# A change to a kernel

A Trainium2 kernel in raw Bass. Each change is traced through the code before it is run; then its result is given, and at the end why.

## The inputs

From the reference program:

~~~python
kernel_name = 'mk_rec_standalone_d1_rec_r8_79e6eb'
_drawn_inputs = setup_inputs
def setup_inputs(seed: int=0):
    np.random.seed(seed)
    _w = jnp.asarray
    def _rec_inputs():
        import jax
        import jax.numpy as jnp
        _rk = jax.random.key(seed)
        r_x = jax.random.randint(jax.random.fold_in(_rk, 1), (1024, 32), 0, 1000, jnp.int32)
        return r_x
    r_x = _rec_inputs()
    def _L0_rec_setup():
        import jax, jax.numpy as jnp
        import numpy as np
        F = 32
        V = 1000
        D = 64
        B = 1024
        P = F * (F - 1) // 2
        IN = F * D + P
        H1, H2, OUT = (1024, 512, 1000)
        key = jax.random.key(seed)
        ks = jax.random.split(key, 8)
        x = jax.random.randint(ks[0], (B, F), 0, V)
        emb_tables = jax.random.normal(ks[1], (F, V, D), dtype=jnp.float32) * 0.05
        W1 = jax.random.normal(ks[2], (IN, H1), dtype=jnp.float32) * (1.0 / np.sqrt(IN))
        b1 = jnp.zeros((H1,), dtype=jnp.float32)
        W2 = jax.random.normal(ks[3], (H1, H2), dtype=jnp.float32) * (1.0 / np.sqrt(H1))
        b2 = jnp.zeros((H2,), dtype=jnp.float32)
        W3 = jax.random.normal(ks[4], (H2, OUT), dtype=jnp.float32) * (1.0 / np.sqrt(H2))
        b3 = jnp.zeros((OUT,), dtype=jnp.float32)
        return {'x': x, 'emb_tables': emb_tables, 'W1': W1, 'b1': b1, 'W2': W2, 'b2': b2, 'W3': W3, 'b3': b3}
    _L0_rec_all = _L0_rec_setup()
    _L0_rec_in = {k: v for k, v in _L0_rec_all.items() if k in ('emb_tables', 'W1', 'b1', 'W2', 'b2', 'W3', 'b3')}
    del _L0_rec_all
    return {'r_x': r_x, 'L0_rec_emb_tables': _L0_rec_in['emb_tables'], 'L0_rec_W1': _L0_rec_in['W1'], 'L0_rec_b1': _L0_rec_in['b1'], 'L0_rec_W2': _L0_rec_in['W2'], 'L0_rec_b2': _L0_rec_in['b2'], 'L0_rec_W3': _L0_rec_in['W3'], 'L0_rec_b3': _L0_rec_in['b3']}
def setup_inputs(seed=0):
    import zlib
    import numpy as np
    out = dict(_drawn_inputs(seed))
    spreads = {'L0_rec_b1': (0.0, 0.384), 'L0_rec_b2': (0.0, 0.312), 'L0_rec_b3': (0.0, 0.1)}
    factors = {'L0_rec_emb_tables': 5.513, 'L0_rec_W1': 5.502}
    for name, (base, spread) in spreads.items():
        noise = np.random.default_rng([zlib.crc32(name.encode()), seed]).standard_normal(out[name].shape)
        drawn = base * np.exp(spread * noise) if base else spread * noise
        out[name] = jnp.asarray(drawn.astype(out[name].dtype))
    for name, factor in factors.items():
        out[name] = (out[name] * factor).astype(out[name].dtype)
    return out
~~~

## The kernel

This version passes the check below. Parts that the changes do not touch are left out, as marked.

~~~python
import concourse.bass as bass
from concourse import mybir
from contextlib import ExitStack
P = 128
B, F, V, D = 1024, 32, 1000, 64
H1, H2, OUT = 1024, 512, 1000
NB = 256
BLOCKS = B // NB
BT = NB // P
KT = F * D // P
GT = 14
LOOKED_UP = ((12, 13, 14, 15),) + ((14, 15),) * (BLOCKS - 1)
GATHERED = tuple((KT - len(tiles)) // 2 for tiles in LOOKED_UP)
VC = 8
HOTS = 2
QB = NB // 4
GROUPS = QB // 16
CROSS = 4
OP = 1024
OT = OP // 8
RAWS = 4
RING = 4
XRING = 16
AHEAD = 3
LOADS_AHEAD = 6
def schedule():
    def emb(n, *tiles):
        for k in tiles:
            yield ("emb", n, k)
    def l2(n, k):
        yield ("l2", n, k)
        if k % 2 == 1:
            yield ("h2", n, k // 2)
    def l3(n, k):
        if n >= 0:
            yield ("l3", n, k)
            yield ("out", n, k)
    def first_block():
        yield ("ones", 0, 0)
        yield ("ones", 0, 1)
        for k in range(4):
            yield ("look", 0, 12 + k)
            yield ("tr", 0, k)
            if k < 3:
                yield ("ones", 0, 2 * k + 2)
            yield from emb(0, 12 + k)
            if k < 3:
                yield ("ones", 0, 2 * k + 3)
            yield from emb(0, k)
        yield ("tr", 0, 4)
        yield from emb(0, 4, 6)
        yield ("tr", 0, 5)
        yield from emb(0, 5)
    def later_block(n):
        yield from emb(n, 14, 0)
        yield ("tr", n, 1)
        yield from emb(n, 1)
        yield ("ones", n, 2)
        yield from l2(n - 1, 0)
        yield ("tr", n, 2)
        yield ("ones", n, 3)
        yield from emb(n, 2)
        yield from l2(n - 1, 1)
        yield ("look", n, 15)
        yield from emb(n, 3)
        yield from l2(n - 1, 2)
        yield ("tr", n, 3)
        yield from emb(n, 4)
        yield from l2(n - 1, 3)
        yield ("tr", n, 4)
        yield from emb(n, 15)
        yield from l3(n - 1, 0)
        yield ("tr", n, 5)
        yield from emb(n, 5)
        yield from l3(n - 1, 1)
        yield ("tr", n, 6)
        yield from emb(n, 6, 7)
    def products(n):
        more = n + 1 < BLOCKS
# ... lines 80 to 99 left out
        for k in range(CROSS):
            yield ("pair", n, k)
        yield ("h1", n)
        yield from l3(n - 1, 3)
    yield from first_block()
    for n in range(BLOCKS):
        if n > 0:
            yield from later_block(n)
# ... lines 108 to 112 left out
def gathers_before_period(n):
    return sum(8 * pairs for pairs in GATHERED[:n]) + 8 + 3 * (n - 1)
def recsys_kernel(nc, x, xt, tables, w1, w2, b2, w3, b3, ident_in, out):
    fp32, fp32r, i32 = mybir.dt.float32, mybir.dt.float32r, mybir.dt.int32
    ALU = mybir.AluOpType
    ACT = mybir.ActivationFunctionType
    ITEMS = list(schedule())
    STEPS = [item for item in ITEMS if item[0] in ("emb", "pair", "l2", "l3", "look")]
    STEP = {item: u for u, item in enumerate(STEPS)}
    SLOTS = [item for item in ITEMS if item[0] in ("tr", "look")]
    SLOT = {item: i for i, item in enumerate(SLOTS)}
    TR = {item: i for i, item in enumerate(item for item in ITEMS if item[0] == "tr")}
    LOOK = {item: i for i, item in enumerate(item for item in ITEMS if item[0] == "look")}
    LOOKED = list(LOOK)
    OUTS = [item for item in ITEMS if item[0] == "out"]
    def used_after(*item):
        return STEP[item] + 1
    def grams_before(*item):
        return sum(o[0] == "gram" for o in ITEMS[:ITEMS.index(item)])
    def slots_before(item):
        return sum(ITEMS.index(slot) < ITEMS.index(item) for slot in SLOTS)
    def outs_before(item):
        return sum(ITEMS.index(o) < ITEMS.index(item) for o in OUTS)
    gd = nc.dram_tensor("gram_scratch", [4 * F, F, QB], fp32, kind="Internal").ap()
    ctx = ExitStack()
    with ctx:
        def sb(name, shape, dt):
            return ctx.enter_context(nc.sbuf_tensor(name, shape, dt))
        def pb(name, shape, dt):
            return ctx.enter_context(nc.psum_tensor(name, shape, dt))
        def sem(name):
            return ctx.enter_context(nc.semaphore(name))
        xi = sb("xi", [P, BLOCKS * BT, F], i32)
        offs = sb("offs", [P, BLOCKS * BT, F], i32)
        idx = sb("idx", [P, BLOCKS * BT, F], i32)
        ident = sb("ident", [P, P], fp32)
        b2s = sb("b2s", [P, H2 // P], fp32)
        b3s = sb("b3s", [OT, OP // OT], fp32)
        warm = sb("warm", [OT, 1], fp32)
        vali = sb("vali", [P, VC], i32)
        vals = sb("vals", [P, VC], fp32)
        xb = sb("xb", [P, 2, 2, NB], i32)
        hot = sb("hot", [P, HOTS, VC, NB], fp32r)
        gap = sb("gap", [P, 256], i32)
        emb = sb("emb", [P, 2, GT, BT, 2 * D], fp32)
# ... lines 158 to 160 left out
        dg = sb("dg", [P, F, QB], fp32)
# ... lines 162 to 164 left out
        h1hi = sb("h1hi", [P, H1 // P, NB], fp32r)
        h1lo = sb("h1lo", [P, H1 // P, NB], fp32r)
        h2f = sb("h2f", [P, H2 // P, NB], fp32)
        h2hi = sb("h2hi", [P, H2 // P, NB], fp32r)
        h2lo = sb("h2lo", [P, H2 // P, NB], fp32r)
        res = sb("res", [OT, 2, 2 * NB], fp32)
        wraw = sb("wraw", [P, RAWS, H1], fp32)
        wsplit = sb("wsplit", [P, RING, 2 * H1], fp32r)
        h1p = pb("h1p", [P, 4, 512], fp32)
        misc = pb("misc", [P, 4, 512], fp32)
        l2p = misc[:, 2:4, :]
        s_const = sem("s_const")
        s_x = sem("s_x")
        s_offs = sem("s_offs")
        s_idx = sem("s_idx")
        s_vali = sem("s_vali")
# ... lines 181 to 188 left out
        s_used = sem("s_used")
        s_t = sem("s_t")
        s_xlo = sem("s_xlo")
        s_xhi = sem("s_xhi")
        s_ztr = sem("s_ztr")
        s_lookhi = sem("s_lookhi")
        s_zlook = sem("s_zlook")
        s_gram = sem("s_gram")
        s_dga = sem("s_dga")
        s_dgv = sem("s_dgv")
        s_gdw = sem("s_gdw")
        s_gc = sem("s_gc")
        s_gcones = sem("s_gcones")
        s_gchi = sem("s_gchi")
        s_gclo = sem("s_gclo")
        s_h1hi = sem("s_h1hi")
        s_h1lo = sem("s_h1lo")
        s_h2f = sem("s_h2f")
        s_h2hi = sem("s_h2hi")
        s_h2lo = sem("s_h2lo")
        s_sig = sem("s_sig")
        s_out = [sem(f"s_out{j}") for j in range(2)]
        block = ctx.enter_context(nc.Block())
        def width(kind):
            return OP if kind == "l3" else H1
        def whi(slot, w=H1):
            return wsplit[:, slot, 0:w]
        def wlo(slot, w=H1):
            return wsplit[:, slot, H1:H1 + w]
        def table_part(slot, half):
            return wsplit[:, slot, :].rearrange("p (g h d) -> p g h d", h=2, d=D)[:, :, half, :]
        def table_raw(u):
            return wraw[:, u % RAWS, :].rearrange("p (g d) -> p g d", d=D)
        def chunk_in_dram(kind, n, k):
            if kind == "emb":
                return w1[k]
            if kind == "pair":
                return w1[KT + k]
            return w2[k] if kind == "l2" else w3[k]
        def two_tiles(m):
            return slice(2 * m, 2 * m + 2)
        def bank_of(*item):
            return misc[:, SLOT[item] % 2, :].rearrange("p (k b) -> p k b", k=2)
        def by_quad(n, m, odd, t):
            half = bank_of("tr", n, m)[D * odd:D * (odd + 1), :, P * t:P * (t + 1)]
            return half.rearrange("d k (c q) -> d c q k", c=4)
        def z_of(m, odd, t):
            at = KT * odd + 2 * m
            return z[D * t:D * (t + 1), :, :, at:at + 2].rearrange("d q c k -> d c q k")
        def quads(half, t):
            return half[:, P * t:P * (t + 1)].rearrange("d (c q) -> d c q", c=4)
        def z_of_tile(k, odd, t):
            return z[D * t:D * (t + 1), :, :, KT * odd + k].rearrange("d q c -> d c q")
        def gram_diagonal(g, c):
            banks = misc[F * c:F * (c + 1), 2 * (g % 2):2 * (g % 2) + 2, :]
            return banks.rearrange("p t (q j) -> p j t q", q=8)[:, F * (c % 2):F * (c % 2 + 1), :, :]
        def dg_of(g, c):
            return dg[F * c:F * (c + 1), :, :].rearrange("p j (t q) -> p j t q", t=BT)[:, :, :, 8 * g:8 * g + 8]
        @block.sync
        def _(sp):
            def load(u):
                if u >= len(STEPS):
                    return
                kind, n, k = STEPS[u]
                if u >= RAWS:
                    sp.wait_ge(s_wlo, u - RAWS + 1)
                if kind == "look":
                    src = bass.AP(tensor=tables.tensor, offset=2 * k * V * D,
                                  ap=[[VC * D, P], [V * D, 2], [1, VC * D]])
                    sp.dma_start(wraw[:, u % RAWS, :].rearrange("p (f e) -> p f e", f=2),
                                 src).then_inc(s_raw[u % RAWS], 16)
                else:
                    sp.dma_start(wraw[:, u % RAWS, 0:width(kind)],
                                 chunk_in_dram(kind, n, k)).then_inc(s_raw[u % RAWS], 16)
            def load_x(i):
                if i >= len(LOOKED):
                    return
                _, n, k = LOOKED[i]
                if i >= 2:
                    sp.wait_ge(s_hot, 2 * (i - 1))
                src = bass.AP(tensor=xt.tensor, offset=2 * k * B + n * NB, ap=[[0, P], [B, 2], [1, NB]])
                sp.dma_start(xb[:, i % 2, :, :], src).then_inc(s_xb[i % 2], 16)
            sp.dma_start(xi[:], x).then_inc(s_x, 16)
            load_x(0)
            load(0)
            load(1)
            sp.dma_start(ident[:], ident_in).then_inc(s_const, 16)
            load_x(1)
            load(2)
            sp.dma_start(b2s[:], b2).then_inc(s_const, 16)
            sp.dma_start(b3s[:], b3).then_inc(s_const, 16)
            for u in range(3, LOADS_AHEAD):
                load(u)
            for kind, n, *k in ITEMS:
# ... lines 283 to 286 left out
                if kind == "gram":
                    if n > 0:
                        sp.wait_ge(s_gc, 128 * n)
                    sp.wait_ge(s_dga, GROUPS * (n + 1))
                    sp.wait_ge(s_dgv, GROUPS * (n + 1))
                    sp.dma_start(gd, dg[:]).then_inc(s_gdw, 16)
                if kind == "move":
                    sp.wait_ge(s_gdw, 16 * (n + 1))
                    if n > 0:
                        sp.wait_ge(s_gclo, n)
                    else:
                        sp.wait_ge(s_gcones, 1)
                    for kk in range(4):
                        for first, rows in ((0, 16), (16, F - 17)):
# ... lines 301 to 303 left out
                            sp.dma_start(gc[at:at + rows, :, :, :].rearrange("i c s q -> i c (s q)"),
                                         src).then_inc(s_gc, 16)
                if kind == "out":
                    j = k[0]
                    sp.wait_ge(s_sig, 4 * n + j + 1)
                    sp.dma_start(out.rearrange("(s p) b -> p s b", p=OT)[:, 2 * j:2 * j + 2, n * NB:(n + 1) * NB],
                                 res[:, j % 2, :].rearrange("p (s b) -> p s b", s=2)).then_inc(s_out[j % 2], 16)
            for j in range(2):
                sp.wait_ge(s_out[j], 32 * BLOCKS)
        @block.gpsimd
        def _(pool):
            nc.gpsimd.iota(offs[:], [[0, BLOCKS * BT], [V, F]], base=0, channel_multiplier=0).then_inc(s_offs, 1)
            nc.gpsimd.iota(vali[:], [[1, VC]], base=0, channel_multiplier=VC).then_inc(s_vali, 1)
            pool.wait_ge(s_vali, 1)
# ... lines 318 to 341 left out
        def _(act):
            def weight_hi(u):
                if u >= len(STEPS):
                    return
                w = width(STEPS[u][0])
                act.wait_ge(s_raw[u % RAWS], 16 * (u // RAWS + 1))
                if u >= RING:
                    act.wait_ge(s_used, u - RING + 1)
                if STEPS[u][0] == "look":
                    nc.scalar.copy(table_part(u % RING, 0), table_raw(u)).then_inc(s_whi, 1)
                else:
                    nc.scalar.copy(whi(u % RING, w), wraw[:, u % RAWS, 0:w]).then_inc(s_whi, 1)
            def transposed_hi(n, m):
                act.wait_ge(s_t, TR["tr", n, m] + 1)
                nc.scalar.copy(xhi[:, two_tiles(m), :], bank_of("tr", n, m)).then_inc(s_xhi, 1)
            def transposed_by_quad(n, m):
                act.wait_ge(s_xlo, SLOT["tr", n, m] + 1)
                for odd in range(2):
                    for t in range(BT):
                        last = nc.scalar.copy(z_of(m, odd, t), by_quad(n, m, odd, t))
                last.then_inc(s_ztr, 1)
            def looked_up_hi(n, k):
                act.wait_ge(s_used, used_after("look", n, k))
                read = bank_of("look", n, k)
                for f in range(2):
                    nc.scalar.copy(xhi[D * f:D * (f + 1), k, :], read[0:D, f, :])
                nc.scalar.copy(xlo[0:D, k, :], read[D:P, 0, :]).then_inc(s_lookhi, 1)
            def gram_copies(n):
                for g in range(GROUPS):
                    act.wait_ge(s_gram, GROUPS * n + g + 1)
                    for c in range(2):
                        last = nc.scalar.copy(dg_of(g, c), gram_diagonal(g, c))
                    last.then_inc(s_dga, 1)
            def pairs_hi(n):
                act.wait_ge(s_gc, 128 * (n + 1))
                if n > 0:
                    act.wait_ge(s_used, used_after("pair", n - 1, CROSS - 1))
                nc.scalar.copy(gchi[:].rearrange("p s (t c q) -> p (s t) c q", t=BT, c=4),
                               gc[:].rearrange("p c s (t q) -> p (s t) c q", t=BT)).then_inc(s_gchi, 1)
            def h1_out(n):
                act.wait_ge(s_used, used_after("pair", n, CROSS - 1))
                for j in range(4):
                    nc.scalar.activation(h1hi[:, 2 * j:2 * j + 2, :], h1p[:, j, :].rearrange("p (i b) -> p i b", i=2),
                                         ACT.Relu).then_inc(s_h1hi, 1)
            def h2_out(n, bank):
                act.wait_ge(s_used, used_after("l2", n, 2 * bank + 1))
                if n > 0:
                    act.wait_ge(s_h2lo, 2 * n)
                for i in range(2):
                    j = 2 * bank + i
                    nc.scalar.activation(h2f[:, j, :], l2p[:, bank, NB * i:NB * (i + 1)], ACT.Relu,
                                         bias=b2s[:, j:j + 1]).then_inc(s_h2f, 1)
            def outputs(n, j):
                act.wait_ge(s_used, used_after("l3", n, j))
                if 2 * n + j // 2 > 0:
                    act.wait_ge(s_out[j % 2], 16 * (2 * n + j // 2))
                for i in range(2):
                    last = nc.scalar.activation(res[:, j % 2, NB * i:NB * (i + 1)],
                                                l2p[0:OT, j % 2, NB * i:NB * (i + 1)], ACT.Sigmoid,
                                                bias=b3s[:, 2 * j + i:2 * j + i + 1])
                last.then_inc(s_sig, 1)
            for u in range(AHEAD):
                weight_hi(u)
            act.wait_ge(s_const, 48)
            nc.scalar.activation(warm[:], b3s[:, 0:1], ACT.Sigmoid)
            to_quads = None
            for kind, n, *k in ITEMS:
                if (kind, n, *k) in STEP:
# ... lines 410 to 418 left out
                if kind == "gram":
                    if n > 0:
                        act.wait_ge(s_gdw, 16 * n)
                    gram_copies(n)
                if kind == "pairs":
                    pairs_hi(n)
                if kind == "h1":
                    h1_out(n)
                if kind == "h2":
                    h2_out(n, k[0])
                if kind == "out":
                    outputs(n, k[0])
        @block.vector
        def _(dve):
            dve.wait_ge(s_x, 16)
            dve.wait_ge(s_offs, 1)
            nc.vector.tensor_tensor(idx[:, 0:BT, :], xi[:, 0:BT, :], offs[:, 0:BT, :], ALU.add).then_inc(s_idx, 1)
            nc.vector.tensor_tensor(idx[:, BT:, :], xi[:, BT:, :], offs[:, BT:, :], ALU.add).then_inc(s_idx, 1)
            def weight_lo(u):
                if u >= len(STEPS):
# ... lines 439 to 451 left out
            def transposed_lo(n, m):
                dve.wait_ge(s_xhi, TR["tr", n, m] + 1)
                nc.vector.tensor_tensor(xlo[:, two_tiles(m), :], bank_of("tr", n, m),
                                        xhi[:, two_tiles(m), :].bitcast(fp32), ALU.subtract).then_inc(s_xlo, 1)
# ... lines 456 to 465 left out
            def gram_copies(n):
                for g in range(GROUPS):
                    dve.wait_ge(s_gram, GROUPS * n + g + 1)
                    for c in range(2, 4):
                        last = nc.vector.tensor_copy(dg_of(g, c), gram_diagonal(g, c))
                    last.then_inc(s_dgv, 1)
            def pairs_lo(n):
                dve.wait_ge(s_gchi, n + 1)
                nc.vector.tensor_tensor(gclo[:].rearrange("p s (t c q) -> p (s t) c q", t=BT, c=4),
                                        gc[:].rearrange("p c s (t q) -> p (s t) c q", t=BT),
                                        gchi[:].bitcast(fp32).rearrange("p s (t c q) -> p (s t) c q", t=BT, c=4),
                                        ALU.subtract).then_inc(s_gclo, 1)
            def split(full, hi, lo, j, full_at, hi_sem, hi_at, lo_sem):
                two = slice(2 * j, 2 * j + 2)
                dve.wait_ge(*full_at)
                nc.vector.tensor_copy(hi[:, two, :], full[:, two, :]).then_inc(hi_sem, 1)
                dve.wait_ge(hi_sem, hi_at)
                nc.vector.tensor_tensor(lo[:, two, :], full[:, two, :], hi[:, two, :].bitcast(fp32),
                                        ALU.subtract).then_inc(lo_sem, 1)
            def h1_split(n):
                if n > 0:
                    dve.wait_ge(s_used, used_after("l2", n - 1, 3))
                for j in range(4):
                    dve.wait_ge(s_h1hi, 4 * n + j + 1)
                    two = slice(2 * j, 2 * j + 2)
                    nc.vector.scalar_tensor_tensor(h1lo[:, two, :], h1p[:, j, :].rearrange("p (i b) -> p i b", i=2), 0.0,
                                                   h1hi[:, two, :].bitcast(fp32), ALU.max,
                                                   ALU.subtract).then_inc(s_h1lo, 1)
            def h2_split(n, j):
                if n > 0:
                    dve.wait_ge(s_used, used_after("l3", n - 1, 3))
                split(h2f, h2hi, h2lo, j, (s_h2f, 4 * n + 2 * j + 2), s_h2hi, 2 * n + j + 1, s_h2lo)
            def compare(h):
                i, f = divmod(h, 2)
                dve.wait_ge(s_xb[i % 2], 16 * (i // 2 + 1))
                if h >= HOTS:
                    dve.wait_ge(s_used, used_after(*LOOKED[(h - HOTS) // 2]))
                for c in range(VC):
                    last = nc.vector.tensor_scalar(hot[:, h % HOTS, c, :], xb[:, i % 2, f, :],
                                                   vals[:, c:c + 1], None, ALU.is_equal)
                last.then_inc(s_hot, 1)
# ... lines 507 to 512 left out
            for kind, n, *k in ITEMS:
# ... lines 514 to 521 left out
                if (kind, n, *k) == ("tr", 0, 4):
                    nc.vector.memset(gc[:], 1.0).then_inc(s_gcones, 1)
                if kind == "gram":
                    if n > 0:
                        dve.wait_ge(s_gdw, 16 * n)
                    gram_copies(n)
                if kind == "pairs":
                    pairs_lo(n)
                if kind == "h1":
                    h1_split(n)
                if kind == "h2":
                    h2_split(n, k[0])
        @block.tensor
        def _(pe):
            def three(dst, slot, cols, hi, lo, start, stop):
                nc.tensor.matmul(dst, whi(slot)[:, cols], hi, start=start, stop=False, skip_group_check=True)
                nc.tensor.matmul(dst, whi(slot)[:, cols], lo, start=False, stop=False, skip_group_check=True)
                return nc.tensor.matmul(dst, wlo(slot)[:, cols], hi, start=False, stop=stop,
                                        skip_group_check=True)
            def slot_free(i, n):
                if i >= 2:
                    pe.wait_ge(*((s_ztr, TR[SLOTS[i - 2]] + 1) if SLOTS[i - 2] in TR else
                                 (s_zlook, LOOK[SLOTS[i - 2]] + 1)))
                if n > 0 and i < slots_before(("gram", n - 1)) + 2:
                    pe.wait_ge(s_dga, GROUPS * n)
                    pe.wait_ge(s_dgv, GROUPS * n)
            def transposes(n, m):
                i = SLOT["tr", n, m]
                if (n, m) == (0, 0):
                    pe.wait_ge(s_const, 48)
                pe.wait_ge(s_emb[n % 2][m], 128 * sum(("tr", b, m) in TR for b in range(n % 2, n + 1, 2)))
                slot_free(i, n)
                for k in range(2):
                    for t in range(BT):
                        last = nc.tensor.transpose(misc[:, i % 2, NB * k + P * t:NB * k + P * (t + 1)],
                                                   emb[:, n % 2, 2 * m + k, t, :], ident[:])
                last.then_inc(s_t, 1)
            def look_up(n, k, slot):
                i, a = SLOT["look", n, k], LOOK["look", n, k]
                slot_free(i, n)
                for f in range(2):
                    pe.wait_ge(s_hot, 2 * a + f + 1)
                    for c in range(VC):
                        last = nc.tensor.matmul(misc[:, i % 2, NB * f:NB * (f + 1)],
                                                wsplit[:, slot, P * (VC * f + c):P * (VC * f + c + 1)],
                                                hot[:, (2 * a + f) % HOTS, c, :], start=(f, c) == (0, 0),
                                                stop=c == VC - 1, skip_group_check=True)
                return last
            def gram(n):
                before = SLOTS[:slots_before(("gram", n))]
                pe.wait_ge(s_ztr, sum(slot in TR for slot in before))
                pe.wait_ge(s_zlook, sum(slot in LOOK for slot in before))
                if n > 0:
                    pe.wait_ge(s_sig, outs_before(("gram", n)))
                for g in range(GROUPS):
                    if g >= 2:
                        pe.wait_ge(s_dga, GROUPS * n + g - 1)
                        pe.wait_ge(s_dgv, GROUPS * n + g - 1)
                    for q in range(8):
                        for h in range(2):
                            for t in range(BT):
                                zq = z[D * t:D * (t + 1), 8 * g + q, 2 * h:2 * h + 2, :].rearrange("d c f -> d (c f)")
                                last = nc.tensor.matmul(misc[D * h:D * (h + 1), 2 * (g % 2) + t, D * q:D * (q + 1)],
                                                        zq, zq, start=True, stop=True)
                    last.then_inc(s_gram, 1)
            def layer1(kind, n, k, slot):
                if kind == "emb":
                    if k in LOOKED_UP[n]:
                        pe.wait_ge(s_xlo, SLOT["look", n, k] + 1)
                    else:
                        pe.wait_ge(s_xlo, SLOT["tr", n, k // 2] + 1)
                    hi, lo = xhi[:, k, :], xlo[:, k, :]
                else:
                    pe.wait_ge(s_gclo, n + 1)
                    hi, lo = gchi[:, k, :], gclo[:, k, :]
                first, final = (kind, k) == ("emb", LOOKED_UP[n][0]), (kind, k) == ("pair", CROSS - 1)
                for j in range(H1 // P):
                    if first and n > 0 and j % 2 == 0:
                        pe.wait_ge(s_h1lo, 4 * (n - 1) + j // 2 + 1)
                    last = three(h1p[:, j // 2, NB * (j % 2):NB * (j % 2 + 1)], slot,
                                 slice(P * j, P * (j + 1)), hi, lo, first and j % 2 == 0, final)
                return last
            def layer2(n, k, slot):
                bank, half = k // 2, k % 2
                if k == 0:
                    if n > 0:
                        pe.wait_ge(s_sig, 4 * n)
                    pe.wait_ge(s_dga, GROUPS * grams_before("l2", n, k))
                    pe.wait_ge(s_dgv, GROUPS * grams_before("l2", n, k))
                for c in range(4):
                    if bank == 0 and c % 2 == 0:
                        pe.wait_ge(s_h1lo, 4 * n + 2 * half + c // 2 + 1)
                    for i in range(2):
                        last = three(l2p[:, bank, NB * i:NB * (i + 1)], slot,
                                     slice(2 * P * c + P * i, 2 * P * c + P * (i + 1)),
                                     h1hi[:, 4 * half + c, :], h1lo[:, 4 * half + c, :],
                                     (half, c, i) == (0, 0, 0), (half, c) == (1, 3))
                return last
            def layer3(n, k, slot):
                if k == 0:
                    pe.wait_ge(s_h2lo, 2 * n + 1)
                if k >= 2:
                    pe.wait_ge(s_sig, 4 * n + k - 1)
                    pe.wait_ge(s_dga, GROUPS * grams_before("l3", n, k))
                    pe.wait_ge(s_dgv, GROUPS * grams_before("l3", n, k))
                for c in range(H2 // P):
                    if (k, c) == (0, 2):
                        pe.wait_ge(s_h2lo, 2 * n + 2)
                    for i in range(2):
                        last = three(l2p[0:OT, k % 2, NB * i:NB * (i + 1)], slot,
                                     slice(2 * OT * c + OT * i, 2 * OT * c + OT * (i + 1)),
                                     h2hi[:, c, :], h2lo[:, c, :], (c, i) == (0, 0), c == 3)
                return last
            for kind, n, *k in ITEMS:
                if kind == "tr":
                    transposes(n, k[0])
                if kind == "gram":
                    gram(n)
                if (kind, n, *k) in STEP:
                    u = STEP[kind, n, k[0]]
                    pe.wait_ge(s_wlo, u + 1)
                    if kind in ("emb", "pair"):
                        last = layer1(kind, n, k[0], u % RING)
# ... lines 645 to 653 left out
    rows = np.full((CROSS, P), -1)
# ... lines 655 to 662 left out
def kernel(r_x, L0_rec_emb_tables, L0_rec_W1, L0_rec_b1, L0_rec_W2, L0_rec_b2, L0_rec_W3, L0_rec_b3):
# ... lines 664 to 668 left out
    rows = pair_rows()
    w_pair = np.zeros((CROSS * P, H1), w1_in.dtype)
    w_pair[rows.ravel() >= 0] = w1_in[rows[rows >= 0]]
    w_pair[F - 1] = np.asarray(L0_rec_b1)
    w1 = np.concatenate([w1_in[:F * D], w_pair]).reshape(KT + CROSS, P, H1)
    w2 = np.asarray(L0_rec_W2).reshape(2, 4, P, 2, 2 * P).transpose(3, 0, 2, 1, 4).reshape(4, P, 8 * P)
    w3_in = np.asarray(L0_rec_W3)
    w3 = np.concatenate([w3_in, np.zeros((H2, OP - OUT), w3_in.dtype)], axis=1).reshape(4, P, 4, 2 * OT).transpose(2, 1, 0, 3).reshape(4, P, 8 * OT)
    arrays = {
        "x": np.asarray(r_x).reshape(BLOCKS * BT, P, F).transpose(1, 0, 2),
        "xt": np.asarray(r_x).T,
        "tables": np.concatenate([np.asarray(L0_rec_emb_tables).reshape(F * V, D), np.zeros((VC * P - V, D), np.float32)]),
        "w1": w1,
        "w2": w2,
        "b2": np.asarray(L0_rec_b2).reshape(H2 // P, P).T,
        "w3": w3,
        "b3": np.concatenate([np.asarray(L0_rec_b3), np.zeros(OP - OUT, np.float32)]).reshape(OP // OT, OT).T,
        "ident": np.eye(P, dtype=np.float32),
    }
    nc = bacc.Bacc("TRN2", target_bir_lowering=False, num_devices=1)
    args = [nc.dram_tensor(k + "_dram", v.shape, mb.dt.from_np(v.dtype), kind="ExternalInput").ap()
            for k, v in arrays.items()]
    out = nc.dram_tensor("out_dram", (OP, B), mb.dt.float32, kind="ExternalOutput").ap()
    recsys_kernel(nc, *args, out)
    r = run_bass_kernel_spmd(nc, [{k + "_dram": np.ascontiguousarray(v) for k, v in arrays.items()}], core_ids=[0])
    return np.ascontiguousarray(np.asarray(r.results[0]["out_dram"])[:OUT].T)
~~~

## The check

Each version is built for the chip and then run in the instruction-level simulator with its race detector on. The run must end, and the outputs must be finite and agree with the reference within bounds. A version can fail by a data race, a semaphore race, a deadlock, NaN or inf, wrong values, a read of memory that it has not written, or a refusal by the build. The simulator fills memory that was never written with NaN and refuses most reads of bytes that still belong to an earlier tile.

## Change 1, to the kernel above

~~~diff
--- before.py
+++ after.py
@@ -16,8 +16,7 @@
 QB = NB // 4
 GROUPS = QB // 16
 CROSS = 4
-OP = 1024
-OT = OP // 8
+HO = OUT // 2
 RAWS = 4
 RING = 4
 XRING = 16
@@ -34,7 +33,8 @@
     def l3(n, k):
         if n >= 0:
             yield ("l3", n, k)
-            yield ("out", n, k)
+            if k % 2 == 1:
+                yield ("out", n, k // 2)
     def first_block():
         yield ("ones", 0, 0)
         yield ("ones", 0, 1)
@@ -52,9 +52,14 @@
         yield ("tr", 0, 5)
         yield from emb(0, 5)
     def later_block(n):
-        yield from emb(n, 14, 0)
+        yield from emb(n, 14)
+        yield ("th", n - 1, 0)
+        yield ("th", n - 1, 1)
+        yield from emb(n, 0)
+        yield ("th", n - 1, 2)
         yield ("tr", n, 1)
         yield from emb(n, 1)
+        yield ("th", n - 1, 3)
         yield ("ones", n, 2)
         yield from l2(n - 1, 0)
         yield ("tr", n, 2)
@@ -100,7 +105,13 @@
         for k in range(CROSS):
             yield ("pair", n, k)
         yield ("h1", n)
+        if not more:
+            yield ("th", n, 0)
+            yield ("th", n, 1)
         yield from l3(n - 1, 3)
+        if not more:
+            yield ("th", n, 2)
+            yield ("th", n, 3)
     yield from first_block()
     for n in range(BLOCKS):
         if n > 0:
@@ -119,10 +130,11 @@
     ITEMS = list(schedule())
     STEPS = [item for item in ITEMS if item[0] in ("emb", "pair", "l2", "l3", "look")]
     STEP = {item: u for u, item in enumerate(STEPS)}
-    SLOTS = [item for item in ITEMS if item[0] in ("tr", "look")]
+    SLOTS = [item for item in ITEMS if item[0] in ("tr", "look", "th")]
     SLOT = {item: i for i, item in enumerate(SLOTS)}
     TR = {item: i for i, item in enumerate(item for item in ITEMS if item[0] == "tr")}
     LOOK = {item: i for i, item in enumerate(item for item in ITEMS if item[0] == "look")}
+    TH = {item: i for i, item in enumerate(item for item in ITEMS if item[0] == "th")}
     LOOKED = list(LOOK)
     OUTS = [item for item in ITEMS if item[0] == "out"]
     def used_after(*item):
@@ -147,8 +159,8 @@
         idx = sb("idx", [P, BLOCKS * BT, F], i32)
         ident = sb("ident", [P, P], fp32)
         b2s = sb("b2s", [P, H2 // P], fp32)
-        b3s = sb("b3s", [OT, OP // OT], fp32)
-        warm = sb("warm", [OT, 1], fp32)
+        b3s = sb("b3s", [P, OUT], fp32)
+        warm = sb("warm", [P, 1], fp32)
         vali = sb("vali", [P, VC], i32)
         vals = sb("vals", [P, VC], fp32)
         xb = sb("xb", [P, 2, 2, NB], i32)
@@ -167,13 +179,15 @@
         h2f = sb("h2f", [P, H2 // P, NB], fp32)
         h2hi = sb("h2hi", [P, H2 // P, NB], fp32r)
         h2lo = sb("h2lo", [P, H2 // P, NB], fp32r)
-        res = sb("res", [OT, 2, 2 * NB], fp32)
+        res = sb("res", [P, 2, HO], fp32)
         wraw = sb("wraw", [P, RAWS, H1], fp32)
         wsplit = sb("wsplit", [P, RING, 2 * H1], fp32r)
         h1p = pb("h1p", [P, 4, 512], fp32)
         misc = pb("misc", [P, 4, 512], fp32)
         l2p = misc[:, 2:4, :]
+        h1s = dg.rearrange("p j q -> p (j q)").rearrange("p (t o) -> p t o", t=BT)
         s_const = sem("s_const")
+        s_b3 = sem("s_b3")
         s_x = sem("s_x")
         s_offs = sem("s_offs")
         s_idx = sem("s_idx")
@@ -201,16 +215,21 @@
         s_gcones = sem("s_gcones")
         s_gchi = sem("s_gchi")
         s_gclo = sem("s_gclo")
+        s_h1p = sem("s_h1p")
+        s_h1s = sem("s_h1s")
+        s_th = sem("s_th")
         s_h1hi = sem("s_h1hi")
         s_h1lo = sem("s_h1lo")
         s_h2f = sem("s_h2f")
         s_h2hi = sem("s_h2hi")
         s_h2lo = sem("s_h2lo")
+        s_l3 = sem("s_l3")
+        s_biased = sem("s_biased")
         s_sig = sem("s_sig")
         s_out = [sem(f"s_out{j}") for j in range(2)]
         block = ctx.enter_context(nc.Block())
         def width(kind):
-            return OP if kind == "l3" else H1
+            return 2 * HO if kind == "l3" else H1
         def whi(slot, w=H1):
             return wsplit[:, slot, 0:w]
         def wlo(slot, w=H1):
@@ -276,7 +295,6 @@
             load_x(1)
             load(2)
             sp.dma_start(b2s[:], b2).then_inc(s_const, 16)
-            sp.dma_start(b3s[:], b3).then_inc(s_const, 16)
             for u in range(3, LOADS_AHEAD):
                 load(u)
             for kind, n, *k in ITEMS:
@@ -290,6 +308,8 @@
                     sp.wait_ge(s_dga, GROUPS * (n + 1))
                     sp.wait_ge(s_dgv, GROUPS * (n + 1))
                     sp.dma_start(gd, dg[:]).then_inc(s_gdw, 16)
+                    if n == 0:
+                        sp.dma_start(b3s[:], bass.AP(tensor=b3.tensor, offset=0, ap=[[0, P], [1, OUT]])).then_inc(s_b3, 16)
                 if kind == "move":
                     sp.wait_ge(s_gdw, 16 * (n + 1))
                     if n > 0:
@@ -304,10 +324,11 @@
                             sp.dma_start(gc[at:at + rows, :, :, :].rearrange("i c s q -> i c (s q)"),
                                          src).then_inc(s_gc, 16)
                 if kind == "out":
-                    j = k[0]
-                    sp.wait_ge(s_sig, 4 * n + j + 1)
-                    sp.dma_start(out.rearrange("(s p) b -> p s b", p=OT)[:, 2 * j:2 * j + 2, n * NB:(n + 1) * NB],
-                                 res[:, j % 2, :].rearrange("p (s b) -> p s b", s=2)).then_inc(s_out[j % 2], 16)
+                    half = k[0]
+                    for t in range(BT):
+                        sp.wait_ge(s_sig, 4 * n + 2 * half + t + 1)
+                        sp.dma_start(out[n * NB + P * t:n * NB + P * (t + 1), HO * half:HO * (half + 1)],
+                                     res[:, t, :]).then_inc(s_out[t], 16)
             for j in range(2):
                 sp.wait_ge(s_out[j], 32 * BLOCKS)
         @block.gpsimd
@@ -379,10 +400,18 @@
                 nc.scalar.copy(gchi[:].rearrange("p s (t c q) -> p (s t) c q", t=BT, c=4),
                                gc[:].rearrange("p c s (t q) -> p (s t) c q", t=BT)).then_inc(s_gchi, 1)
             def h1_out(n):
-                act.wait_ge(s_used, used_after("pair", n, CROSS - 1))
-                for j in range(4):
-                    nc.scalar.activation(h1hi[:, 2 * j:2 * j + 2, :], h1p[:, j, :].rearrange("p (i b) -> p i b", i=2),
-                                         ACT.Relu).then_inc(s_h1hi, 1)
+                act.wait_ge(s_gdw, 16 * (n + 1))
+                for half in range(2):
+                    for t in range(BT):
+                        if (half, t) == (1, BT - 1):
+                            act.wait_ge(s_used, used_after("pair", n, CROSS - 1))
+                        else:
+                            act.wait_ge(s_h1p, 3 * n + 2 * half + t + 1)
+                        nc.scalar.activation(h1s[:, t, 512 * half:512 * (half + 1)], h1p[:, 2 * half + t, :],
+                                             ACT.Relu).then_inc(s_h1s, 1)
+            def h1_hi(n, m):
+                act.wait_ge(s_th, TH["th", n, m] + 1)
+                nc.scalar.copy(h1hi[:, two_tiles(m), :], bank_of("th", n, m)).then_inc(s_h1hi, 1)
             def h2_out(n, bank):
                 act.wait_ge(s_used, used_after("l2", n, 2 * bank + 1))
                 if n > 0:
@@ -391,19 +420,14 @@
                     j = 2 * bank + i
                     nc.scalar.activation(h2f[:, j, :], l2p[:, bank, NB * i:NB * (i + 1)], ACT.Relu,
                                          bias=b2s[:, j:j + 1]).then_inc(s_h2f, 1)
-            def outputs(n, j):
-                act.wait_ge(s_used, used_after("l3", n, j))
-                if 2 * n + j // 2 > 0:
-                    act.wait_ge(s_out[j % 2], 16 * (2 * n + j // 2))
-                for i in range(2):
-                    last = nc.scalar.activation(res[:, j % 2, NB * i:NB * (i + 1)],
-                                                l2p[0:OT, j % 2, NB * i:NB * (i + 1)], ACT.Sigmoid,
-                                                bias=b3s[:, 2 * j + i:2 * j + i + 1])
-                last.then_inc(s_sig, 1)
+            def outputs(n, half):
+                for t in range(BT):
+                    act.wait_ge(s_biased, 4 * n + 2 * half + t + 1)
+                    nc.scalar.activation(res[:, t, :], res[:, t, :], ACT.Sigmoid).then_inc(s_sig, 1)
             for u in range(AHEAD):
                 weight_hi(u)
-            act.wait_ge(s_const, 48)
-            nc.scalar.activation(warm[:], b3s[:, 0:1], ACT.Sigmoid)
+            act.wait_ge(s_const, 32)
+            nc.scalar.activation(warm[:], b2s[:, 0:1], ACT.Sigmoid)
             to_quads = None
             for kind, n, *k in ITEMS:
                 if (kind, n, *k) in STEP:
@@ -424,6 +448,8 @@
                     pairs_hi(n)
                 if kind == "h1":
                     h1_out(n)
+                if kind == "th":
+                    h1_hi(n, k[0])
                 if kind == "h2":
                     h2_out(n, k[0])
                 if kind == "out":
@@ -482,15 +508,22 @@
                 dve.wait_ge(hi_sem, hi_at)
                 nc.vector.tensor_tensor(lo[:, two, :], full[:, two, :], hi[:, two, :].bitcast(fp32),
                                         ALU.subtract).then_inc(lo_sem, 1)
-            def h1_split(n):
-                if n > 0:
-                    dve.wait_ge(s_used, used_after("l2", n - 1, 3))
-                for j in range(4):
-                    dve.wait_ge(s_h1hi, 4 * n + j + 1)
-                    two = slice(2 * j, 2 * j + 2)
-                    nc.vector.scalar_tensor_tensor(h1lo[:, two, :], h1p[:, j, :].rearrange("p (i b) -> p i b", i=2), 0.0,
-                                                   h1hi[:, two, :].bitcast(fp32), ALU.max,
-                                                   ALU.subtract).then_inc(s_h1lo, 1)
+            def h1_lo(n, m):
+                dve.wait_ge(s_h1hi, TH["th", n, m] + 1)
+                nc.vector.tensor_tensor(h1lo[:, two_tiles(m), :], bank_of("th", n, m),
+                                        h1hi[:, two_tiles(m), :].bitcast(fp32), ALU.subtract).then_inc(s_h1lo, 1)
+            def biased(n, half):
+                if (n, half) == (0, 0):
+                    dve.wait_ge(s_b3, 16)
+                for t in range(BT):
+                    if t == 0:
+                        dve.wait_ge(s_l3, 2 * n + half + 1)
+                    else:
+                        dve.wait_ge(s_used, used_after("l3", n, 2 * half + 1))
+                    if 2 * n + half > 0:
+                        dve.wait_ge(s_out[t], 16 * (2 * n + half))
+                    nc.vector.tensor_tensor(res[:, t, :], l2p[:, t, 0:HO], b3s[:, HO * half:HO * (half + 1)],
+                                            ALU.add).then_inc(s_biased, 1)
             def h2_split(n, j):
                 if n > 0:
                     dve.wait_ge(s_used, used_after("l3", n - 1, 3))
@@ -527,8 +560,10 @@
                     gram_copies(n)
                 if kind == "pairs":
                     pairs_lo(n)
-                if kind == "h1":
-                    h1_split(n)
+                if kind == "th":
+                    h1_lo(n, k[0])
+                if kind == "out":
+                    biased(n, k[0])
                 if kind == "h2":
                     h2_split(n, k[0])
         @block.tensor
@@ -538,19 +573,38 @@
                 nc.tensor.matmul(dst, whi(slot)[:, cols], lo, start=False, stop=False, skip_group_check=True)
                 return nc.tensor.matmul(dst, wlo(slot)[:, cols], hi, start=False, stop=stop,
                                         skip_group_check=True)
-            def slot_free(i, n):
+            def by_sample(dst, slot, cols, hi, lo, start, stop):
+                nc.tensor.matmul(dst, hi, whi(slot)[:, cols], start=start, stop=False, skip_group_check=True)
+                nc.tensor.matmul(dst, lo, whi(slot)[:, cols], start=False, stop=False, skip_group_check=True)
+                return nc.tensor.matmul(dst, hi, wlo(slot)[:, cols], start=False, stop=stop, skip_group_check=True)
+            def slot_free(i):
                 if i >= 2:
-                    pe.wait_ge(*((s_ztr, TR[SLOTS[i - 2]] + 1) if SLOTS[i - 2] in TR else
-                                 (s_zlook, LOOK[SLOTS[i - 2]] + 1)))
-                if n > 0 and i < slots_before(("gram", n - 1)) + 2:
-                    pe.wait_ge(s_dga, GROUPS * n)
-                    pe.wait_ge(s_dgv, GROUPS * n)
+                    last = SLOTS[i - 2]
+                    if last in TR:
+                        pe.wait_ge(s_ztr, TR[last] + 1)
+                    elif last in LOOK:
+                        pe.wait_ge(s_zlook, LOOK[last] + 1)
+                    else:
+                        pe.wait_ge(s_h1lo, TH[last] + 1)
+                grams = grams_before(*SLOTS[i])
+                if grams > 0 and i < slots_before(("gram", grams - 1)) + 2:
+                    pe.wait_ge(s_dga, GROUPS * grams)
+                    pe.wait_ge(s_dgv, GROUPS * grams)
+            def results_transposed(n, m):
+                i = SLOT["th", n, m]
+                pe.wait_ge(s_h1s, 4 * n + 2 * (m // 2) + 2)
+                slot_free(i)
+                for k in range(2):
+                    for t in range(BT):
+                        last = nc.tensor.transpose(misc[:, i % 2, NB * k + P * t:NB * k + P * (t + 1)],
+                                                   h1s[:, t, P * (2 * m + k):P * (2 * m + k + 1)], ident[:])
+                last.then_inc(s_th, 1)
             def transposes(n, m):
                 i = SLOT["tr", n, m]
                 if (n, m) == (0, 0):
-                    pe.wait_ge(s_const, 48)
+                    pe.wait_ge(s_const, 32)
                 pe.wait_ge(s_emb[n % 2][m], 128 * sum(("tr", b, m) in TR for b in range(n % 2, n + 1, 2)))
-                slot_free(i, n)
+                slot_free(i)
                 for k in range(2):
                     for t in range(BT):
                         last = nc.tensor.transpose(misc[:, i % 2, NB * k + P * t:NB * k + P * (t + 1)],
@@ -558,7 +612,7 @@
                 last.then_inc(s_t, 1)
             def look_up(n, k, slot):
                 i, a = SLOT["look", n, k], LOOK["look", n, k]
-                slot_free(i, n)
+                slot_free(i)
                 for f in range(2):
                     pe.wait_ge(s_hot, 2 * a + f + 1)
                     for c in range(VC):
@@ -572,7 +626,9 @@
                 pe.wait_ge(s_ztr, sum(slot in TR for slot in before))
                 pe.wait_ge(s_zlook, sum(slot in LOOK for slot in before))
                 if n > 0:
-                    pe.wait_ge(s_sig, outs_before(("gram", n)))
+                    pe.wait_ge(s_h1lo, sum(slot in TH for slot in before))
+                if n > 0:
+                    pe.wait_ge(s_biased, 2 * outs_before(("gram", n)))
                 for g in range(GROUPS):
                     if g >= 2:
                         pe.wait_ge(s_dga, GROUPS * n + g - 1)
@@ -595,17 +651,22 @@
                     pe.wait_ge(s_gclo, n + 1)
                     hi, lo = gchi[:, k, :], gclo[:, k, :]
                 first, final = (kind, k) == ("emb", LOOKED_UP[n][0]), (kind, k) == ("pair", CROSS - 1)
-                for j in range(H1 // P):
-                    if first and n > 0 and j % 2 == 0:
-                        pe.wait_ge(s_h1lo, 4 * (n - 1) + j // 2 + 1)
-                    last = three(h1p[:, j // 2, NB * (j % 2):NB * (j % 2 + 1)], slot,
-                                 slice(P * j, P * (j + 1)), hi, lo, first and j % 2 == 0, final)
+                for half in range(2):
+                    for t in range(BT):
+                        b = 2 * half + t
+                        if first and n > 0:
+                            pe.wait_ge(s_h1s, 4 * (n - 1) + b + 1)
+                        tile = slice(P * t, P * (t + 1))
+                        last = by_sample(h1p[:, b, :], slot, slice(512 * half, 512 * (half + 1)),
+                                         hi[:, tile], lo[:, tile], first, final)
+                        if final and b < 3:
+                            last.then_inc(s_h1p, 1)
                 return last
             def layer2(n, k, slot):
                 bank, half = k // 2, k % 2
                 if k == 0:
                     if n > 0:
-                        pe.wait_ge(s_sig, 4 * n)
+                        pe.wait_ge(s_biased, 4 * n)
                     pe.wait_ge(s_dga, GROUPS * grams_before("l2", n, k))
                     pe.wait_ge(s_dgv, GROUPS * grams_before("l2", n, k))
                 for c in range(4):
@@ -618,23 +679,30 @@
                                      (half, c, i) == (0, 0, 0), (half, c) == (1, 3))
                 return last
             def layer3(n, k, slot):
-                if k == 0:
-                    pe.wait_ge(s_h2lo, 2 * n + 1)
-                if k >= 2:
-                    pe.wait_ge(s_sig, 4 * n + k - 1)
+                half, rows = divmod(k, 2)
+                if half == 0:
+                    pe.wait_ge(s_h2lo, 2 * n + rows + 1)
+                if k == 2:
                     pe.wait_ge(s_dga, GROUPS * grams_before("l3", n, k))
                     pe.wait_ge(s_dgv, GROUPS * grams_before("l3", n, k))
-                for c in range(H2 // P):
-                    if (k, c) == (0, 2):
-                        pe.wait_ge(s_h2lo, 2 * n + 2)
-                    for i in range(2):
-                        last = three(l2p[0:OT, k % 2, NB * i:NB * (i + 1)], slot,
-                                     slice(2 * OT * c + OT * i, 2 * OT * c + OT * (i + 1)),
-                                     h2hi[:, c, :], h2lo[:, c, :], (c, i) == (0, 0), c == 3)
+                for t in range(BT):
+                    if (k, t) == (0, 1):
+                        pe.wait_ge(s_h2f, 4 * n + 4)
+                    if k == 2:
+                        pe.wait_ge(s_biased, 4 * n + t + 1)
+                    tile = slice(P * t, P * (t + 1))
+                    for c in range(2):
+                        last = by_sample(l2p[:, t, 0:HO], slot, slice(HO * c, HO * (c + 1)),
+                                         h2hi[:, 2 * rows + c, tile], h2lo[:, 2 * rows + c, tile],
+                                         (rows, c) == (0, 0), (rows, c) == (1, 1))
+                    if (rows, t) == (1, 0):
+                        last.then_inc(s_l3, 1)
                 return last
             for kind, n, *k in ITEMS:
                 if kind == "tr":
                     transposes(n, k[0])
+                if kind == "th":
+                    results_transposed(n, k[0])
                 if kind == "gram":
                     gram(n)
                 if (kind, n, *k) in STEP:
@@ -672,8 +740,7 @@
     w_pair[F - 1] = np.asarray(L0_rec_b1)
     w1 = np.concatenate([w1_in[:F * D], w_pair]).reshape(KT + CROSS, P, H1)
     w2 = np.asarray(L0_rec_W2).reshape(2, 4, P, 2, 2 * P).transpose(3, 0, 2, 1, 4).reshape(4, P, 8 * P)
-    w3_in = np.asarray(L0_rec_W3)
-    w3 = np.concatenate([w3_in, np.zeros((H2, OP - OUT), w3_in.dtype)], axis=1).reshape(4, P, 4, 2 * OT).transpose(2, 1, 0, 3).reshape(4, P, 8 * OT)
+    w3 = np.asarray(L0_rec_W3).reshape(2, 2, P, 2, HO).transpose(3, 0, 2, 1, 4).reshape(4, P, 2 * HO)
     arrays = {
         "x": np.asarray(r_x).reshape(BLOCKS * BT, P, F).transpose(1, 0, 2),
         "xt": np.asarray(r_x).T,
@@ -682,13 +749,13 @@
         "w2": w2,
         "b2": np.asarray(L0_rec_b2).reshape(H2 // P, P).T,
         "w3": w3,
-        "b3": np.concatenate([np.asarray(L0_rec_b3), np.zeros(OP - OUT, np.float32)]).reshape(OP // OT, OT).T,
+        "b3": np.asarray(L0_rec_b3),
         "ident": np.eye(P, dtype=np.float32),
     }
     nc = bacc.Bacc("TRN2", target_bir_lowering=False, num_devices=1)
     args = [nc.dram_tensor(k + "_dram", v.shape, mb.dt.from_np(v.dtype), kind="ExternalInput").ap()
             for k, v in arrays.items()]
-    out = nc.dram_tensor("out_dram", (OP, B), mb.dt.float32, kind="ExternalOutput").ap()
+    out = nc.dram_tensor("out_dram", (B, OUT), mb.dt.float32, kind="ExternalOutput").ap()
     recsys_kernel(nc, *args, out)
     r = run_bass_kernel_spmd(nc, [{k + "_dram": np.ascontiguousarray(v) for k, v in arrays.items()}], core_ids=[0])
-    return np.ascontiguousarray(np.asarray(r.results[0]["out_dram"])[:OUT].T)
+    return np.asarray(r.results[0]["out_dram"])
~~~

### Trace

1. The hunks in order.
   - Constants: `OP`, `OT` go and `HO` = 500.
   - Schedule: `l3` yields an `out` only for odd k. `th` items enter `later_block` and the tail of `products`.
   - Tables: `SLOTS` gains `th`; new `TH`.
   - Buffers: `b3s` [128,1000], `res` [128,2,500], `h1s` a view of `dg`. New semaphores `s_b3`, `s_h1p`, `s_h1s`, `s_th`, `s_l3`, `s_biased`.
   - SP: `b3s` is loaded after the first `gd` store; output DMAs go per t.
   - ACT: `h1_out` writes `h1s`, `h1_hi` copies from a misc bank, `outputs` applies the sigmoid in place, and the warm-up reads `b2s`.
   - DVE: `h1_lo` and `biased` replace `h1_split`.
   - PE: `by_sample`, a new `slot_free`, `results_transposed`, new waits in `gram`, reshaped layers 1 and 3, layer 2 waits on `s_biased`.
   - Host: `w3`, `b3` and `out` are laid out anew.

2. Is there space? Per partition:
   - xi, offs, idx 3072; ident 512; b2s 16; b3s 4000; warm, vali, vals 68; xb 4096; hot 16384; gap 1024; emb 28672.
   - z, inferred from its views as 32·4·32 fp32, 16384; xhi and xlo, inferred, 32768; dg 8192; gc, gchi, gclo, inferred, 12288.
   - h1hi and h1lo 16384; the h2 trio 12288; res 4000; wraw 16384; wsplit 32768.
   - The sum is 209300 bytes. The Trainium skill (SBUF page) gives about 208 KiB usable, which is 212992. It fits, by about 3,500 bytes, with the three inferred groups taken from their uses.

3. Does `h1s` over `dg` destroy live data? `dg` holds 32·64 = 2048 floats, and `h1s` is [128, 2, 1024], the same size. `h1_out(n)` begins with `act.wait_ge(s_gdw, 16 * (n + 1))`, so the store of gram n has read `dg`. Gram n+1 copies into `dg` only after `s_gram`, and PE's `gram` first waits `s_h1lo` for every `th` before it; for n=1 that is 4. Each such count follows a transpose that read `h1s`. The reuse is ordered.

4. Layer 1 banks. b = 2·half+t gives 0..3; each holds 512 columns, one bank, with 128 samples as stationary columns. `start=first` falls once per bank. The final chunk increments `s_h1p` for b = 0,1,2, so ACT's waits in block 0 are 1,2,3 and the fourth is `s_used`; in block 3 they are 10,11,12. The next block's first chunk waits `s_h1s` at 4(n-1)+b+1, so Relu has read that bank. Counts agree.

5. Transposing back. `th` m writes features 2m and 2m+1 at `NB * k + P * t`, which matches `two_tiles(m)`. `pe.wait_ge(s_h1s, 4 * n + 2 * (m // 2) + 2)` gives 2,2,4,4 in block 0: both sample tiles of the needed half are present. `ident` was loaded before; with the `b3s` load removed the total of `s_const` is 32, which both changed waits use.

6. Layer 3 and outputs. k=0,1 serve half 0 and k=2,3 serve half 1. Bank t has one start, at rows=0, c=0. `s_l3` rises after rows=1, t=0, and `s_used` covers t=1. `biased(0,0)` waits for `b3s`. Later ones wait `s_out[t]` at 16·(2n+half), the earlier store from `res[:, t]`. SP waits for `s_sig`. Two stores per block on each semaphore give 32·BLOCKS. These close.

7. `SLOT` now numbers `th` items too. Who else uses `SLOT` as a count? Bank choice `SLOT % 2` is sound for all three kinds. But two unchanged places compare it with a semaphore: ACT's `act.wait_ge(s_xlo, SLOT["tr", n, m] + 1)` and PE's `pe.wait_ge(s_xlo, SLOT["tr", n, k // 2] + 1)`, as well as the look form. Which instructions raise `s_xlo`? `transposed_lo` does so by one. `looked_up_lo` is left out, but the diff does not touch it. In the passing code its count fits one per look: slot 0 is look 12 and slot 1 is tr 0, and a wait of 2 for tr 0 would be met by the look alone if it gave two. The new `h1_lo` ends `.then_inc(s_h1lo, 1)` and never raises `s_xlo`. The count and the index therefore part after the first `th`.

8. Walk block 1. Let S be the number of tr and look slots before `("th", 0, 0)`; no `th` precedes them, so `s_xlo` can reach S there. Then come th 0 (slot S), th 1 (S+1), th 2 (S+2), tr(1,1) (S+3), th 3 (S+4), tr(1,2) (S+5), followed by `emb(1, 2)`. Its k // 2 is 1, so PE waits for `s_xlo` ≥ S+4. PE has issued only tr(1,1) and tr(1,2) since S, so at most S+2 can be posted.

9. Can a later slot supply the missing two? The next is `("look", 1, 15)`, which PE issues after `emb(1, 2)` and layer 2 chunk 1. PE runs this queue's waits in program order, so it never reaches that look. DVE cannot post the low half of a slot that PE has not written. Nothing else printed raises `s_xlo`. The wait is unsatisfiable.

10. Could an engine stop earlier? ACT's `transposed_by_quad(1, 1)` also waits for S+4, and whenever it is dispatched it has the same shortage; lines 410 to 418, which place it, are left out. An ACT stuck there stops `s_whi` and the weight splits. The kind of failure stays the same.

11. Does something fail before `emb(1, 2)`? Block 0 has no `th` slots, so its indices still equal its counts. The new `slot_free` waits on the true consumer of slot i-2, `s_h1lo` for a `th`. The gram half of that function covers banks 0 and 1 after the last gram. No earlier unordered access shows in the printed lines.

12. Ranking: the `s_xlo` threshold offset by `th` slots is certain on every schedule and is met in block 1, before any layer 3 output. The aliasing of `dg` and the tight space close. The forecast is a hang: PE waits on `s_xlo` for a value that only work behind it could produce.

Verdict before the run: it deadlocks (chance of passing: 3 in 100).

### Result

The version deadlocked.

~~~text
DeadlockException: Deadlock detected!
simulate(): machine quiescent with 19 timeline(s) still parked — deadlock:
  Core 0: ACT waits for DVE, DVE waits for ACT.
  Core 0: ACT is stuck at I-1483 (TensorCopy, kernel.py:382): s_xlo (Sem133) is 13 and must be
~~~

## Trying a fix

Steps 7 and 10 found this fault. `s_xlo` stands at 13, which is S+1; ACT's `TensorCopy` matches `transposed_by_quad(1, 1)`, whose threshold is S+4, or 16; the message is cut before its own number. Bank positions need an index apart from this count.

~~~diff
--- before.py
+++ after.py
@@ -132,5 +132,6 @@
     STEP = {item: u for u, item in enumerate(STEPS)}
     SLOTS = [item for item in ITEMS if item[0] in ("tr", "look", "th")]
-    SLOT = {item: i for i, item in enumerate(SLOTS)}
+    PLACE = {item: i for i, item in enumerate(SLOTS)}
+    SLOT = {item: i for i, item in enumerate(item for item in SLOTS if item[0] != "th")}
     TR = {item: i for i, item in enumerate(item for item in ITEMS if item[0] == "tr")}
     LOOK = {item: i for i, item in enumerate(item for item in ITEMS if item[0] == "look")}
@@ -248,5 +249,5 @@
             return slice(2 * m, 2 * m + 2)
         def bank_of(*item):
-            return misc[:, SLOT[item] % 2, :].rearrange("p (k b) -> p k b", k=2)
+            return misc[:, PLACE[item] % 2, :].rearrange("p (k b) -> p k b", k=2)
         def by_quad(n, m, odd, t):
             half = bank_of("tr", n, m)[D * odd:D * (odd + 1), :, P * t:P * (t + 1)]
@@ -592,5 +593,5 @@
                     pe.wait_ge(s_dgv, GROUPS * grams)
             def results_transposed(n, m):
-                i = SLOT["th", n, m]
+                i = PLACE["th", n, m]
                 pe.wait_ge(s_h1s, 4 * n + 2 * (m // 2) + 2)
                 slot_free(i)
@@ -601,5 +602,5 @@
                 last.then_inc(s_th, 1)
             def transposes(n, m):
-                i = SLOT["tr", n, m]
+                i = PLACE["tr", n, m]
                 if (n, m) == (0, 0):
                     pe.wait_ge(s_const, 32)
@@ -612,5 +613,5 @@
                 last.then_inc(s_t, 1)
             def look_up(n, k, slot):
-                i, a = SLOT["look", n, k], LOOK["look", n, k]
+                i, a = PLACE["look", n, k], LOOK["look", n, k]
                 slot_free(i)
                 for f in range(2):
~~~

`SLOT` again counts only the items that raise `s_xlo`, so ACT's threshold becomes 13 and every other `s_xlo` wait follows, likely including any in left-out lines. `PLACE` keeps bank parity and `slot_free` in issue order. The risks are a left-out line that picks a bank through `SLOT`, and a later fault in layer 3 or the outputs that the hang hid. The printed counts there close, so passing is likely. Chance of passing: 80 in 100.

The patched version passed the check.

The run confirms that the repaired `SLOT` count ends the hang and that no later fault stops the version in the simulator; it was not run on a chip. The patch cures the fault, adds no wait and gives up no part of the change. The cause's "13, which is S+1" and the forecast's threshold of 13 rest on left-out lines of `products`. The hunks ran only together.

## Why change 1 failed

The deciding rule comes from the code: an index serves as a wait's threshold only where it follows the count of that semaphore. Before the change, `SLOTS` held only tr and look items, so a place in that list was also a count of `s_xlo`. A chip would hang too, since the value can never be reached; the Trainium skill's page on debugging hangs lists unsatisfiable semaphore waits as a cause.

The trace in hindsight. Step 7 decided it by separating slot index from `s_xlo` count; step 10 named the ACT wait that fits the message. Step 8 is false in "PE has issued only tr(1,1) and tr(1,2) since S, so at most S+2 can be posted". `slot_free` makes tr(1,2) wait for the `s_ztr` of tr(1,1), which the stuck ACT copy must post, so the limit is S+1. Step 9's "the missing two" inherits this error: three are missing from S+4. Step 12 is false in "PE waits on `s_xlo`": the reported wait is ACT's, and PE cannot reach `emb(1, 2)`. The space sum, 209300 with about 3,500 spare, recounts correctly but rests on inferred shapes for z, xhi, xlo and the gc group. Step 7's one increment per look was inferred across left-out lines; the patched version's pass fits it.

To carry over. When a new kind of item joins a shared slot list, check every use of the slot index as a semaphore threshold: either the new kind raises that semaphore once per item, or the threshold needs an index that leaves the kind out. Then follow the slot-reuse waits too, to see how far each engine gets.
